# A change to a kernel

A Trainium2 kernel in raw Bass. Each change is traced through the code before it is run; then its result is given, and at the end why.

## The inputs

From the reference program:

~~~python
kernel_name = 'mk_macaron_d1_jaxref_r8_e076c8'
~~~

The reference program's inputs, by name, type and shape:

~~~text
L0_attn_hidden_states: float32 [8, 256, 256]
L0_attn_Wq: float32 [256, 192]
L0_attn_Wk: float32 [256, 192]
L0_attn_Wv: float32 [256, 384]
L0_attn_Wa: float32 [256, 6]
L0_attn_Wb: float32 [256, 6]
L0_attn_Wg: float32 [256, 384]
L0_attn_Wo: float32 [384, 256]
L0_attn_conv_wq: float32 [192, 4]
L0_attn_conv_wk: float32 [192, 4]
L0_attn_conv_wv: float32 [384, 4]
L0_attn_A_log: float32 [6]
L0_attn_dt_bias: float32 [6]
L0_attn_norm_weight: float32 [64]
L0_ffn_gate_w: float32 [8, 256]
L0_ffn_w1: float32 [8, 256, 176]
L0_ffn_w2: float32 [8, 176, 256]
L0_ffn_w3: float32 [8, 256, 176]
L0_ffn_sw1: float32 [256, 176]
L0_ffn_sw2: float32 [176, 256]
L0_ffn_sw3: float32 [256, 176]
~~~

## The kernel

This version passes the check below. Parts that the changes do not touch are left out, as marked.

~~~python
from contextlib import ExitStack
import concourse.bass as bass
from concourse import mybir
ALU = mybir.AluOpType
ACT = mybir.ActivationFunctionType
AX_X = mybir.AxisListType.X
F32 = mybir.dt.float32
F32R = mybir.dt.float32r
BF16 = mybir.dt.bfloat16
P = 128
B, T, D = 8, 256, 256
CH = 32
NQ = P // CH
NG = B // NQ
NC = T // CH
NT = NG * NC
KD = D // P
NP = NT // 2
TOK = NT * P
E, HID = 8, 176
HT = (E * HID + HID + P - 1) // P
HF = HT * P
CHUNK = 512
NCHUNK = TOK // CHUNK
TPC = CHUNK // P
H, DK, DV = 6, 32, 64
QK, VD = H * DK, H * DV
FEAT = 2 * QK + VD
FM = FEAT // P
GAB = VD + 2 * H
KO = VD // P
INST = NT * H
IH = INST // 32
TAPS = 4
PAD = TAPS - 1
EARLY = 2
# ... lines 37 to 48 stand in the diff
    same = p[:, None] // CH == p[None, :] // CH
    c[:, C_ID:C_ID + P] = np.eye(P)
    c[:, C_TRI:C_TRI + P] = same & (p[:, None] <= p[None, :])
    c[:, C_STR:C_STR + P] = same & (p[:, None] > p[None, :])
    c[:, C_BLK:C_BLK + P] = same
    t = np.arange(CH)
    c[:, C_INC:C_INC + CH] = (p % CH)[:, None] <= t[None, :]
# ... lines 56 to 64 stand in the diff
    ctx = ExitStack()
    base = (nc.sbuf_base + 63) // 64 * 64
    room = nc.sbuf_usable_end - base
    def at(name, off, shape, dt=F32):
        size = 2 if dt == BF16 else 4
        n = size
        for s in shape[1:]:
            n *= s
        assert off + n <= room, (name, off + n, room)
        return nc.alloc_sbuf_tensor_at(name, shape, dt, offset=base + off)
    def sem(name):
        return ctx.enter_context(nc.semaphore(name))
    KB = 1024
    xres = at("xres", 0, [P, NT, D])
# ... lines 79 to 88 stand in the diff
    o += 4 * NT * 2
    vareps = at("vareps", o, [P, NT])
    o += 4 * NT
    stdev = at("stdev", o, [P, NT])
    o += 4 * NT
# ... lines 94 to 97 left out
    o += 16 * D
    F = (o + 63) // 64 * 64
    triu = ident[:, C_TRI:C_TRI + P]
    strict = ident[:, C_STR:C_STR + P]
    blocks = ident[:, C_BLK:C_BLK + P]
# ... lines 103 to 108 stand in the diff
    ffn = []
    for f in range(2):
        t = {}
        for n, name in enumerate(["w1h", "w1l", "w3h", "w3l"]):
            t[name] = at(f"{name}_{f}", F + n * WB, [P, KD, HF], F32R)
        for n, name in enumerate(["w2h", "w2l"]):
            t[name] = at(f"{name}_{f}", F + (4 + n) * WB, [P, HT, D], F32R)
        r = F + 6 * WB
        early = r if f == 0 else 16 * KB
        t["r1"] = at(f"r1_{f}", early, [P, KD, HF])
        t["r3"] = at(f"r3_{f}", early + WB, [P, KD, HF])
        t["r2"] = at(f"r2_{f}", r + 2 * WB, [P, HT, D])
        C4 = 4 * CHUNK
        t["s"] = at(f"s_{f}", r, [P, 2, CHUNK])
        t["p"] = at(f"p_{f}", r + 2 * C4, [P, 2, CHUNK])
        t["a"] = at(f"a_{f}", r + 4 * C4, [P, 2, CHUNK])
# ... lines 125 to 142 stand in the diff
            t[name] = at(f"{name}_{f}", r, [P, NT])
# ... lines 144 to 151 stand in the diff
    wgab_r = at("wgab_r", FEND + 4 * KD * FEAT, [P, KD, GAB])
    o = FEND + 4 * KD * FEAT + 4 * KD * GAB
    wo_r = at("wo_r", o, [P, KO, D])
    AEND = o + 4 * KO * D
    woh = at("woh", F, [P, KO, D], F32R)
# ... lines 157 to 163 left out
    wqkvh = at("wqkvh", o, [P, KD, FEAT], F32R)
    wqkvl = at("wqkvl", o + 4 * KD * FEAT, [P, KD, FEAT], F32R)
    o += 8 * KD * FEAT
    wgabh = at("wgabh", o, [P, KD, GAB], F32R)
# ... lines 168 to 202 left out
    ol = at("ol", TL + 4 * SB, [P, NG, KO, P], F32R)
    R = at("R", XN, [P, NG, VD])
    rhsd = at("rhsd", TL, [P, INST, CH])
    ltn = at("ltn", TL, [P, INST, CH])
    sqs = [at("sq0", XN, [P, NT // 2, P]), at("sq1", TL + 4 * TOK, [P, NT // 2, P])]
    ysums = [ysum0, at("ysum1", TL, [P, B, T])] * (FM // 2)
    ysums[FM - 1] = at("ysum5", 40 * KB, [P, B, T])
    o = TL + 5 * SB
    assert o >= AEND and o >= TL + SL
# ... lines 212 to 214 left out
    o += 64
    nwt = at("nwt", o, [P, 1])
    kq = at("kq", 16 * KB, [P, 2, NT, QK])
    X = at("X", 16 * KB, [P, IH, CH, CH])
# ... lines 219 to 236 stand in the diff
        pe.matmul(dst, ll, rh, start=start, stop=False, **kw)
        pe.matmul(dst, lh, rl, start=False, stop=False, **kw)
        return pe.matmul(dst, lh, rh, start=False, stop=stop, **kw)
# ... lines 240 to 251 stand in the diff
            for key, w, sw, sm in (("r1", w1, sw1, "rw1"), ("r3", w3, sw3, "rw3")):
                for k in range(KD):
                    sp.dma_start(t[key][:, k, 0:RT].rearrange("p (e h) -> p e h", e=E),
                                 w[:, k * P:(k + 1) * P, :].rearrange("e p h -> p e h")).then_inc(s[sm], 16)
                    sp.dma_start(t[key][:, k, RT:RT + HID], sw[k * P:(k + 1) * P, :]).then_inc(s[sm], 16)
        def load_gate(f):
            for k in range(KD):
                sp.dma_start(ffn[f]["gr"][:, k, :], gate_w[k * P:(k + 1) * P, :]).then_inc(s["rgate"], 16)
        def load_down(f):
            t = ffn[f]
            n = RT // P
            sp.dma_start(t["r2"][:, 0:n, :],
                         w2.rearrange("e h d -> (e h) d").rearrange("(n p) d -> p n d", p=P)).then_inc(s["rw2"], 16)
# ... lines 265 to 271 stand in the diff
            r = slice(k * P, (k + 1) * P)
            sp.dma_start(wqkv_r[:, k, 0:QK], wq[r, :]).then_inc(s["rattn"], 16)
            sp.dma_start(wqkv_r[:, k, QK:2 * QK], wk[r, :]).then_inc(s["rattn"], 16)
            sp.dma_start(wqkv_r[:, k, 2 * QK:FEAT], wv[r, :]).then_inc(s["rattn"], 16)
            sp.dma_start(wgab_r[:, k, 0:VD], wg[r, :]).then_inc(s["rattn"], 16)
            sp.dma_start(wgab_r[:, k, VD:VD + H], wa[r, :]).then_inc(s["rattn"], 16)
            sp.dma_start(wgab_r[:, k, VD + H:GAB], wb[r, :]).then_inc(s["rattn"], 16)
        sp.dma_start(wo_r[:, :, :], wo.rearrange("(k p) d -> p k d", p=P)).then_inc(s["rattn"], 16)
        row = 0
        for w, rows in ((cwq, QK), (cwk, QK), (cwv, VD)):
            done = 0
            while done < rows:
                m, p0 = divmod(row, P)
                n = min(P - p0, rows - done)
                sp.dma_start(cw[p0:p0 + n, m, :], w[done:done + n, :]).then_inc(s["small_in"], 16)
                done += n
                row += n
        sp.dma_start(alog[:, :], a_log).then_inc(s["small_in"], 16)
# ... lines 290 to 295 stand in the diff
            for q in range(NQ):
                sp.dma_start(tri_out[q, n].rearrange("n s t -> s n t"),
                             ltn[CH * q:CH * q + CH, n, :]).then_inc(s["tri_w"], 16)
        sp.wait_ge(s["tri_w"], 16 * NQ * NG)
        sp.dma_start(X[:, :, :, :].rearrange("p h s t -> p (h s t)"),
                     tri_out.rearrange("q (n h) s t -> (q n) (h s t)", h=IH)).then_inc(s["tri_r"], 16)
        sp.wait_ge(s["inv_ok"], 2)
        sp.dma_start(inv_in.rearrange("q (n h) s t -> (q n) (h s t)", h=IH),
                     U[:, :, :, :].rearrange("p h s t -> p (h s t)")).then_inc(s["inv_w"], 16)
        sp.wait_ge(s["inv_w"], 16)
        for sm, c in (("inv_a", slice(0, EARLY)), ("inv_r", slice(EARLY, NC))):
            for g in range(NG):
                n = slice((g * NC + c.start) * H, (g * NC + c.stop) * H)
                for q in range(NQ):
                    sp.dma_start(tt[CH * q:CH * q + CH, n, :],
                                 inv_in[q, n].rearrange("n s t -> s n t")).then_inc(s[sm], 16)
        load_up(1)
        sp.wait_ge(s["o_ok"], NC)
# ... lines 314 to 333 stand in the diff
                for k in range(KD):
# ... lines 335 to 365 stand in the diff
            with pe.Fori(0, NCHUNK) as i:
                c = bass.ds(i * CHUNK, CHUNK)
                steps = HT * NCHUNK * f + i * HT
                def down(j):
                    pe.wait_ge(s["alo_ok"], steps + j + 2)
                    if j == 0:
                        pe.wait_ge(s["res_ok"], 1 + i + NCHUNK * f)
                    for q in range(TPC):
                        dst = ps[:, 6 + q // 2, (q % 2) * D:(q % 2 + 1) * D]
                        tok = slice(q * P, (q + 1) * P)
                        mm = acc3(pe, dst, t["ahi"][:, j % 3, tok], t["alo"][:, j % 3, tok],
                                  t["w2h"][:, j, :], t["w2l"][:, j, :],
                                  j == 0 and q % 2 == 0, j == HT - 1, skip_group_check=True)
                    mm.then_inc(s["ystep"], 1)
                for j in range(HT):
                    hid = slice(j * P, (j + 1) * P)
                    pe.wait_ge(s["silu_ok"], 1 + steps + max(j - 1, 0))
                    for k in range(KD):
                        mm = acc3(pe, ps[:, j % 2, :], t["w1h"][:, k, hid], t["w1l"][:, k, hid],
                                  xhi[:, k, c], xlo[:, k, c], k == 0, k == KD - 1)
# ... lines 386 to 395 stand in the diff
                down(HT - 1)
        def project():
            pe.wait_ge(s["xlo_ok"], 2 * NP)
            pe.wait_ge(s["attn_lo"], 2)
# ... lines 400 to 406 left out
            def features(m):
                for ch in range(NCHUNK):
                    n = bank()
                    c = slice(ch * CHUNK, (ch + 1) * CHUNK)
                    f = slice(m * P, (m + 1) * P)
                    for k in range(KD):
                        mm = acc3(pe, ps[:, n, :], wqkvh[:, k, f], wqkvl[:, k, f], xhi[:, k, c], xlo[:, k, c],
                                  k == 0, k == KD - 1)
                    mm.then_inc(s["pj_ok"], 1)
            def gate_tiles(r):
                for i in range(4 * r, 4 * r + 4):
                    n = bank()
                    c = slice(i * P, (i + 1) * P)
                    for k in range(KD):
                        mm = acc3(pe, ps[:, n, 0:GAB], xhi[:, k, c], xlo[:, k, c], wgabh[:, k, :], wgabl[:, k, :],
                                  k == 0, k == KD - 1)
                    mm.then_inc(s["pj_ok"], 1)
            def turn(m):
                pe.wait_ge(s["conv_ok"], m + 1)
                for r in range(4):
                    if m > 0:
                        pe.wait_ge(s["tq_ev"], 4 * (m - 1) + r + 1)
                    for i in range(4):
                        g, c = divmod(4 * r + i, NC)
                        mm = pe.transpose(ps[:, 4 + r, i * P:(i + 1) * P],
# ... lines 432 to 445 left out
        def decays():
# ... lines 447 to 449 left out
            for r, m in enumerate((triu, strict, blocks)):
                mm = pe.matmul(ps[:, 0, r * INST:(r + 1) * INST], m, gall, start=True, stop=True)
# ... lines 452 to 461 left out
        def grams(turn):
# ... lines 463 to 466 left out
            for i in range(INST):
# ... lines 468 to 476 left out
                for q in range(NQ):
                    r = slice(CH * q, CH * q + CH)
                    mm = pe.matmul(ps[r, bank, (i % 8) * 2 * CH:(i % 8 + 1) * 2 * CH], kT[r, n, f], kq[r, :, n, f],
# ... lines 480 to 482 left out
        def chunk_steps():
# ... lines 484 to 494 left out
            def predict(c):
                pe.wait_ge(s["S_ok"], c)
                for g, h, r, v in each():
                    mm = pe.matmul(ps[r, g, v], kT[r, g * NC + c, h * DK:(h + 1) * DK], S[r, c % 2, g, v],
                                   start=True, stop=True)
                mm.then_inc(s["r_ok"], 1)
            def within(c):
                for g, h, r, v in each():
                    mm = pe.matmul(ps[r, 4 + g, v], dec[r, (g * NC + c) * H + h, :], dlt[r, g, v],
                                   start=(c == 0 and h == 0), stop=True, skip_group_check=True)
                mm.then_inc(s["o_ok"], 1)
            def turn(c):
                pe.wait_ge(s["on_ok"], c + 1)
                for g in range(NG):
                    if c > 0:
                        pe.wait_ge(s["wo_ev"], NG * (c - 1) + g + 1)
                    for k in range(KO):
                        mm = pe.transpose(ps[:, 6 + g, k * P:(k + 1) * P],
# ... lines 513 to 515 left out
            def deltas(c):
# ... lines 517 to 519 left out
                for g, h, r, v in each():
                    mm = pe.matmul(ps[r, 2 + g, v], tt[r, (g * NC + c) * H + h, :], R[r, g, v],
# ... lines 522 to 528 left out
            def update(c):
                for g, h, r, v in each():
                    mm = pe.matmul(ps[r, g, v], qkv[r, g * NC + c, QK + h * DK:QK + (h + 1) * DK],
                                   dlt[r, g, v], start=True, stop=True)
                mm.then_inc(s["su_ok"], 1)
            def project_out(c):
                for g in range(NG):
                    pe.wait_ge(s["ol_ok"], NG * c + g + 1)
                    for k in range(KO):
                        mm = acc3(pe, ps[:, 6 + g, 0:D], oh[:, g, k, :], ol[:, g, k, :],
# ... lines 539 to 558 left out
        pe.sem_inc(s["ystep"], 1)
# ... lines 560 to 565 left out
        feed_forward(1)
    @block.scalar
    def _(act):
        def layernorm(ph):
# ... lines 570 to 603 stand in the diff
                def high(j):
                    act.wait_ge(s["a_ok"], steps + j + 2)
                    act.wait_ge(s["ystep"], 1 + steps + max(j - 2, 0))
                    act.copy(t["ahi"][:, j % 3, :], t["a"][:, j % 2, :]).then_inc(s["ahi_ok"], 1)
                for j in range(HT):
                    act.wait_ge(s["h_ok"], steps + j + 1)
                    act.wait_ge(s["p_ok"], 1 + steps + max(j - 1, 0))
                    act.activation(t["s"][:, j % 2, :], ps[:, j % 2, :], ACT.Silu).then_inc(s["silu_ok"], 1)
                    if j >= 1:
                        high(j - 1)
                high(HT - 1)
        def project():
            act.wait_ge(s["rattn"], 16 * 13)
            act.wait_ge(s["res_ok"], 1 + NCHUNK)
            act.copy(wqkvh[:, :, :], wqkv_r[:, :, :]).then_inc(s["attn_hi"], 1)
            act.copy(wgabh[:, :, :], wgab_r[:, :, :]).then_inc(s["attn_hi"], 1)
            act.wait_ge(s["wo_sc"], 1)
            act.copy(woh[:, :, :], wo_r[:, :, :]).then_inc(s["wo_sc"], 1)
        def convolve():
            act.wait_ge(s["small_in"], 16 * 11)
# ... lines 624 to 631 left out
            def features(m):
                for ch in range(NCHUNK):
                    n = job[0]
                    job[0] += 1
                    g, half = divmod(ch, 2)
# ... lines 637 to 694 left out
        def chunk_steps():
# ... lines 696 to 702 left out
            def high(c):
                for g in range(NG):
                    act.wait_ge(s["ot_ok"], NG * c + g + 1)
                    if c > 0:
                        act.wait_ge(s["wo_ok"], NG * (c - 1) + g + 1)
                    act.copy(oh[:, g, :, :].rearrange("p k t -> p (k t)"),
                             ps[:, 6 + g, 0:KO * P]).then_inc(s["oh_ok"], 1)
            def deltas(c):
                act.wait_ge(s["d_ok"], c + 1)
                act.copy(dlt[:, :, :], ps[:, 2:4, 0:VD]).then_inc(s["dlt_ok"], 1)
            def deviation(c):
                cs = slice(c * NG * H, (c + 1) * NG * H)
# ... lines 715 to 722 left out
                if c < NC:
                    deltas(c)
                if 0 < c <= NC:
                    deviation(c - 1)
# ... lines 727 to 742 stand in the diff
        def split_weights(f):
            t = ffn[f]
            RT = (E + 1) * HID
            for raw in ("r1", "r3"):
                pool.memset(t[raw][:, :, RT:HF], 0.0).then_inc(s["padz"], 1)
# ... lines 748 to 764 stand in the diff
        def feed_forward(f):
            t = ffn[f]
            pool.wait_ge(s["cT_ok"], 2 * (f + 1))
            with pool.Fori(0, NCHUNK) as i:
                steps = HT * NCHUNK * f + i * HT
                for j in range(HT):
                    pool.wait_ge(s["ahi_ok"], steps + j + 1)
                    pool.tensor_tensor(t["alo"][:, j % 3, :], t["a"][:, j % 2, :],
                                       t["ahi"][:, j % 3, :].bitcast(F32), ALU.subtract).then_inc(s["alo_ok"], 1)
        def attention():
            pool.wait_ge(s["res_ok"], 1 + NCHUNK)
            pool.memset(cb[:, :, :, 0:PAD], 0.0).then_inc(s["cbz"], 1)
            pool.wait_ge(s["attn_hi"], 2)
            pool.tensor_tensor(wqkvl[:, :, :], wqkv_r[:, :, :], wqkvh[:, :, :].bitcast(F32),
                               ALU.subtract).then_inc(s["attn_lo"], 1)
            pool.tensor_tensor(wgabl[:, :, :], wgab_r[:, :, :], wgabh[:, :, :].bitcast(F32),
                               ALU.subtract).then_inc(s["attn_lo"], 1)
            pool.wait_ge(s["wo_sc"], 2)
            pool.tensor_tensor(wol[:, :, :], wo_r[:, :, :], woh[:, :, :].bitcast(F32),
                               ALU.subtract).then_inc(s["wo_sc"], 1)
# ... lines 785 to 788 left out
            pool.tensor_tensor(rhsd[:, :, :], gall.unsqueeze(2).broadcast_to((P, INST, CH)),
                               incl.unsqueeze(1).broadcast_to((P, INST, CH)), ALU.mult).then_inc(s["rhsd_ok"], 1)
            pool.wait_ge(s["cum_ok"], 1 + INST * CH // 512)
            pool.wait_ge(s["dec_ok"], INST * CH // 512)
            pool.tensor_tensor(ltn[:, :, :], dec[:, :, :], nstrict.unsqueeze(1).broadcast_to((P, INST, CH)),
                               ALU.mult).then_inc(s["mask_ok"], 1)
            pool.wait_ge(s["mask_ok"], 1)
            pool.tensor_tensor(dec[:, :, :], dec[:, :, :], incl.unsqueeze(1).broadcast_to((P, INST, CH)),
                               ALU.mult).then_inc(s["mask_ok"], 1)
# ... lines 798 to 812 left out
        def first_rows():
# ... lines 814 to 816 left out
            for c in range(CH - 1):
                rows, cols = min(c + 1, POOL_ROWS), CH - 1 - c
                tmp = tmpP[:, :, 0:rows * cols].rearrange("p h (j i) -> p h j i", j=rows)
                pool.tensor_tensor(tmp, X[:, :, c:c + 1, c + 1:CH].broadcast_to((P, IH, rows, cols)),
                                   U[:, :, 0:rows, c:c + 1].broadcast_to((P, IH, rows, cols)),
                                   ALU.mult).then_inc(s["row_ok"], 1)
# ... lines 823 to 831 left out
        pool.sem_inc(s["alo_ok"], 1)
# ... lines 833 to 836 left out
        pool.wait_ge(s["inv_w"], 16)
# ... lines 838 to 840 left out
    def _(v):
        chain = [0]
        def link(ins):
            chain[0] += 1
            ins.then_inc(s["dch"], 1)
# ... lines 846 to 862 stand in the diff
                if n >= 4:
                    v.wait_ge(s["tr_ok"], NT * ph + n - 3)
                v.tensor_scalar(xn[:, n % 4, :], xres[:, n, :], moments[:, n, 0:1], rstd[:, n:n + 1],
                                ALU.subtract, ALU.mult).then_inc(s["xn_ok"], 1)
            for n in range(4):
                normal(n)
            for m in range(NP):
                v.wait_ge(s["xhi_ok"], NP * ph + m + 1)
                c = slice(m * 2 * P, (m + 1) * 2 * P)
                v.tensor_tensor(xlo[:, :, c], ps[:, m % 4, :].rearrange("p (k t) -> p k t", k=KD),
                                xhi[:, :, c].bitcast(F32), ALU.subtract).then_inc(s["xlo_ok"], 1)
                for n in (2 * m + 4, 2 * m + 5):
                    if n < NT:
# ... lines 876 to 944 stand in the diff
                v.wait_ge(s["tap_ok"], m + 1)
                v.wait_ge(s["cbz"], 1)
                for i in range(1, PAD):
                    link(v.scalar_tensor_tensor(out=ysums[m][:, :, :], in0=cb[:, m % 2, :, i:i + T],
                                                scalar=cw[:, m, i:i + 1], in1=ysums[m][:, :, :],
                                                op0=ALU.mult, op1=ALU.add))
            def last_tap(m):
                if m > 0:
                    v.wait_ge(s["tq_ok"], 4 * m)
                for b in range(B):
                    g, q = divmod(b, NQ)
# ... lines 956 to 961 left out
            def square_sums(m):
                per = P // DK
                for r in range(2):
                    v.wait_ge(s["sq_ok"], 2 * m + r + 1)
                    v.tensor_reduce(ss_qk[:, r * NT // 2:(r + 1) * NT // 2, m * per:(m + 1) * per],
                                    sqs[r][:, :, :].rearrange("p n (h d) -> p n h d", d=DK), AX_X,
                                    ALU.add).then_inc(s["l2_ss"], 1)
            def softplus_in():
                v.wait_ge(s["pj_ev"], (FM - 1) * NCHUNK + NT)
# ... lines 971 to 991 left out
                link(v.scalar_tensor_tensor(out=m_["sp"][:, :, :], in0=m_["z"][:, :, :], scalar=0.0,
                                            in1=m_["lnw"][:, :, :], op0=ALU.max, op1=ALU.add))
# ... lines 994 to 1016 left out
            for r in range(2):
                half = slice(r * NT // 2, (r + 1) * NT // 2)
# ... lines 1019 to 1037 left out
        def triangles():
# ... lines 1039 to 1048 left out
            for c in range(POOL_ROWS, CH - 1):
                rows, cols = c + 1 - POOL_ROWS, CH - 1 - c
                tmp = tmpU[:, :, 0:rows * cols].rearrange("p h (j i) -> p h j i", j=rows)
                mine = slice(POOL_ROWS, c + 1)
# ... lines 1053 to 1059 left out
        def chunk_steps():
# ... lines 1061 to 1063 left out
            def residues(c):
# ... lines 1065 to 1073 left out
                if c < NC - 1:
                    gt = ge[:, 2, :].rearrange("p (n h) -> p n h", h=H)[:, c:NT:NC, :].unsqueeze(3).broadcast_to(
# ... lines 1076 to 1078 left out
            def low(c):
                for g in range(NG):
                    v.wait_ge(s["oh_ok"], NG * c + g + 1)
                    v.tensor_tensor(ol[:, g, :, :].rearrange("p k t -> p (k t)"), ps[:, 6 + g, 0:KO * P],
                                    oh[:, g, :, :].rearrange("p k t -> p (k t)").bitcast(F32),
                                    ALU.subtract).then_inc(s["ol_ok"], 1)
            def mean_square(c):
# ... lines 1086 to 1092 left out
                v.tensor_scalar(rms, rms, 1.0 / DV, EPS, ALU.mult, ALU.add).then_inc(s["ost_ok"], 1)
            def state(c):
# ... lines 1095 to 1097 left out
                else:
                    v.tensor_tensor(S[:, (c + 1) % 2, :, :], tmpS[:, :, :], ps[:, 0:2, 0:VD], ALU.add).then_inc(s["S_ok"], 1)
            def normalize(c):
                ov = qkv[:, c:NT:NC, 2 * QK:FEAT]
                ov4 = ov.rearrange(heads, h=H)
                std = small["ostd"][:, :, :].rearrange(flat)[:, c * NG * H:(c + 1) * NG * H]
                v.wait_ge(s["osd_ok"], c + 1)
                link(v.reciprocal(std, std))
                r4 = std.rearrange("p (g h) -> p g h", g=NG).unsqueeze(3).broadcast_to((P, NG, H, DV))
                link(v.tensor_tensor(ov4, ov4, r4, ALU.mult))
                v.tensor_tensor(ov, ov, silug[:, c:NT:NC, :], ALU.mult).then_inc(s["on_ok"], 1)
            def residual(c):
                for g in range(NG):
# ... lines 1111 to 1119 stand in the diff
                    mean_square(c - 1)
                if c < NC - 1:
                    state(c)
                if 0 < c <= NC:
# ... lines 1124 to 1130 stand in the diff
        feed_forward(0)
        v.wait_ge(s["res_ok"], 1 + NCHUNK)
        v.wait_ge(s["small_in"], 16 * 11)
        v.wait_ge(s["rattn"], 16 * 13)
        v.tensor_scalar(wo_r[:, :, :], wo_r[:, :, :], nwt[:, 0:1], None, ALU.mult).then_inc(s["wo_sc"], 1)
# ... lines 1136 to 1145 left out
def kernel(**inputs):
# ... lines 1147 to 1152 left out
    for name in [f"L0_attn_{n}" for n in _INS] + [f"L0_ffn_{n}" for n in _FFN] + ["constants"]:
# ... lines 1154 to 1162 left out
        args.append(nc.dram_tensor(f"in_{name}_dram", a.shape, _mybir.dt.from_np(a.dtype), kind="ExternalInput").ap())
    args.append(nc.dram_tensor("out_0_dram", (B, T, D), _mybir.dt.float32, kind="ExternalOutput").ap())
# ... lines 1165 to 1167 left out
~~~

## The check

Each version is built for the chip and then run in the instruction-level simulator with its race detector on. The run must end, and the outputs must be finite and agree with the reference within bounds. A version can fail by a data race, a semaphore race, a deadlock, NaN or inf, wrong values, a read of memory that it has not written, or a refusal by the build. The simulator fills memory that was never written with NaN and refuses most reads of bytes that still belong to an earlier tile. The race detector takes semaphore waits and drains, with what follows from them, as order. Queue order serves between TensorE's matmuls and transposes, except in the row-tile case below; on another engine it does not order a compute instruction's write after an earlier compute instruction's read, whatever the distance. It also counts as data races, when nothing orders them, two engines on one PSUM bank and 32-partition quadrant, reads included; two matmuls from different row tiles of one tiling mode into one bank and quadrant; and two Pool instructions in which different Q7 cores both read or both write the same 16 partitions, the cores being counted from each operand's start partition. A wait on an engine's compute instruction covers its earlier compute instructions. Most reads of SBUF or PSUM bytes last written under another tensor's name are refused, padding included.

## Change 1, to the kernel above

~~~diff
--- before.py
+++ after.py
@@ -37,12 +37,26 @@
 POOL_ROWS = 3
 ROUTE = E + 1
 EPS = 1e-5
+RING = 4
+assert (HT - 1) % RING == 0
+def slot(j):
+    return j % RING if j < HT - 1 else RING
+def pieces(j):
+    out, p = [], 0
+    while p < P:
+        e = min((j * P + p) // HID, E)
+        q = P if e == E else min(P, (e + 1) * HID - j * P)
+        out.append((p, q, e))
+        p = q
+    return out
+def arrived(j, upto=None):
+    return 16 * sum(len(pieces(m)) for m in range(HT if upto is None else upto + 1) if slot(m) == slot(j))
 C_ID, C_TRI, C_STR, C_BLK = 0, P, 2 * P, 3 * P
 C_INC = 4 * P
 C_NST = C_INC + CH
 C_TIE = C_NST + CH
-C_SEL = C_TIE + E * E
-C_ALL = C_SEL + HF
+C_THR = C_TIE + E * E
+C_ALL = C_THR + E
 def constants(np):
     c = np.zeros((P, C_ALL), np.float32)
     p = np.arange(P)
@@ -56,9 +70,7 @@
     c[:, C_NST:C_NST + CH] = -1.0 * ((p % CH)[:, None] < t[None, :])
     e = np.arange(E)
     c[:, C_TIE:C_TIE + E * E] = (e[None, :] < e[:, None]).reshape(1, E * E)
-    j = np.arange(HF)
-    for r in range(3 * ROUTE):
-        c[r, C_SEL:C_SEL + HF] = (j // HID == r % ROUTE) & (j < (E + 1) * HID)
+    c[:, C_THR:C_THR + E] = e + 0.5 - (E - 2)
     return c
 def macaron(nc, x, wq, wk, wv, wg, wa, wb, wo, cwq, cwk, cwv, a_log, dt_bias, nw, gate_w,
             w1, w2, w3, sw1, sw2, sw3, consts, out):
@@ -79,10 +91,8 @@
     xhi = at("xhi", 16 * KB, [P, KD, TOK], F32R)
     xlo = at("xlo", 32 * KB, [P, KD, TOK], F32R)
     o = 48 * KB
-    ident = at("ident", o, [P, 4 * P + 2 * CH + E * E])
-    o += 4 * (4 * P + 2 * CH + E * E)
-    identb = at("identb", o, [P, P], BF16)
-    o += 2 * P
+    ident = at("ident", o, [P, C_ALL])
+    o += 4 * C_ALL
     stats = at("stats", o, [P, NT, 6])
     o += 4 * NT * 6
     moments = at("moments", o, [P, NT, 2])
@@ -103,6 +113,7 @@
     incl = ident[:, C_INC:C_INC + CH]
     nstrict = ident[:, C_NST:C_NST + CH]
     tie = ident[:, C_TIE:C_TIE + E * E]
+    places = ident[:, C_THR:C_THR + E]
     WB = 4 * KD * HF
     W2B = 4 * HT * D
     assert WB == W2B
@@ -125,18 +136,16 @@
         t["ahi"] = at(f"ahi_{f}", r + 6 * C4, [P, 3, CHUNK], F32R)
         t["alo"] = at(f"alo_{f}", r + 9 * C4, [P, 3, CHUNK], F32R)
         r += 3 * WB
-        t["sel"] = at(f"sel_{f}", r, [P, HF], BF16)
-        r += 2 * HF
-        t["cT"] = at(f"cT_{f}", r, [P, TOK], BF16)
-        r += 2 * TOK
+        t["cring"] = at(f"cring_{f}", r, [P, RING + 1, CHUNK])
+        r += 4 * (RING + 1) * CHUNK
         t["sT"] = at(f"sT_{f}", r, [P, TOK])
         t["gt"] = at(f"gt_{f}", r, [P, NT, E, E])
-        t["eq"] = at(f"eq_{f}", r + 4 * NT * E * E, [P, NT, E, E])
+        t["cT"] = at(f"cT_{f}", r, [P, TOK])
         r += 4 * TOK
         for name in ["gr", "gh", "gl"]:
             t[name] = at(f"{name}_{f}", r, [P, KD, E], F32 if name == "gr" else F32R)
             r += 4 * KD * E
-        for name in ["sc", "rank", "ss"]:
+        for name in ["sc", "rank", "less", "ss"]:
             t[name] = at(f"{name}_{f}", r, [P, NT, E])
             r += 4 * NT * E
         for name in ["cs", "cr"]:
@@ -144,8 +153,6 @@
             r += 4 * NT
         t["c9"] = at(f"c9_{f}", r, [P, NT, ROUTE])
         r += 4 * NT * ROUTE
-        t["c3"] = at(f"c3_{f}", r, [P, NT, 3 * ROUTE], BF16)
-        r += 2 * NT * 3 * ROUTE
         ffn.append(t)
     FEND = (r + 63) // 64 * 64
     wqkv_r = at("wqkv_r", FEND, [P, KD, FEAT])
@@ -219,18 +226,19 @@
     U = at("U", 16 * KB + SL, [P, IH, CH, CH])
     S = at("S", 42 * KB, [P, 2, NG, VD])
     ps = ctx.enter_context(nc.psum_tensor("ps", [P, 8, 512], F32))
+    comb = [nc.dram_tensor(f"comb_{f}", [ROUTE, TOK], F32, kind="Internal").ap() for f in range(2)]
     tri_out = nc.dram_tensor("tri_out", [NQ, INST, CH, CH], F32, kind="Internal").ap()
     inv_in = nc.dram_tensor("inv_in", [NQ, INST, CH, CH], F32, kind="Internal").ap()
-    names = ("x_in const_in rw1 rw3 rw2 rgate rattn small_in x_out tri_w tri_r inv_w inv_a inv_r "
-             "const_ok w1h_ok w3h_ok w2h_ok w1l_ok w3l_ok w2l_ok wgt_hi wgt_lo attn_hi attn_lo wo_sc "
-             "ln_var ln_sd xn_ok tr_ok xhi_ok xlo_ok "
-             "sc_ok sig_ok scT_ok c3_ok c3T_ok cT_ok "
-             "h_ok uc_ok silu_ok p_ok a_ok ahi_ok alo_ok ystep y_ok res_ok "
+    names = ("x_in0 x_in1 const_in rw1 rw3 rw2 rgate rattn small_in x_out tri_w tri_r inv_w inv_a inv_r "
+             "w1h_ok w3h_ok w2h_ok w1l_ok w3l_ok w2l_ok wgt_hi wgt_lo attn_hi attn_lo wo_sc "
+             "st_ok ln_var ln_sd xn_ok tr_ok xhi_ok xlo_ok "
+             "sc_ok sig_ok scT_ok c9_ok c9T_ok cT_ok comb_w "
+             "h_ok u_ok silu_ok p_ok a_ok ahi_ok alo_ok ystep y_ok res_ok "
              "padz cbz pj_ok pj_ev tap_ok conv_ok sq_ok tq_ok tq_ev dch "
              "l2_ss l2_sd z_ok ez_ok w_ok lnw_ok g_ok cum_ok ge_ok rhsd_ok dec_ok beta_ok kb_ok qk_ok "
              "kT_ok qT_ok mask_ok gm_ok gm_ev gm_n scaled_ok u_init row_ok inv_ok "
              "r_ok R_ok d_ok dlt_ok o_ok o_ev su_ok S_ok ost_ok osd_ok on_ok ot_ok oh_ok ol_ok wo_ok wo_ev kE_ok").split()
-    s = {n: sem(n) for n in names}
+    s = {n: sem(n) for n in names + [f"cr{r}" for r in range(RING + 1)]}
     def gview(r):
         return r.rearrange("p (c b t) -> p c b t", c=TPC, b=NQ)
     def acc3(pe, dst, lh, ll, rh, rl, start, stop, **kw):
@@ -240,12 +248,6 @@
     block = ctx.enter_context(nc.Block())
     @block.sync
     def _(sp):
-        for b in range(B):
-            g, q = divmod(b, NQ)
-            sp.dma_start(xres[CH * q:CH * q + CH, g * NC:(g + 1) * NC, :],
-                         x[b].rearrange("(c t) d -> t c d", t=CH)).then_inc(s["x_in"], 16)
-        sp.dma_start(ident[:, :], consts[:, 0:C_SEL]).then_inc(s["const_in"], 16)
-        sp.dma_start(ffn[0]["sT"][:, 0:HF], consts[:, C_SEL:C_ALL]).then_inc(s["const_in"], 16)
         RT = E * HID
         def load_up(f):
             t = ffn[f]
@@ -265,7 +267,37 @@
             sp.dma_start(t["r2"][:, n, :], sw2[0:P, :]).then_inc(s["rw2"], 16)
             sp.wait_ge(s["padz"], 3 * (f + 1))
             sp.dma_start(t["r2"][0:HID - P, n + 1, :], sw2[P:HID, :]).then_inc(s["rw2"], 16)
+        sp.dma_start(ident[:, :], consts[:, :]).then_inc(s["const_in"], 16)
+        def expert_weights(f):
+            t = ffn[f]
+            def tile(i, j):
+                for p0, p1, e in pieces(j):
+                    sp.dma_start(t["cring"][p0:p1, slot(j), :],
+                                 comb[f][e:e + 1, bass.ds(i * CHUNK, CHUNK)].broadcast_to((p1 - p0, CHUNK))
+                                 ).then_inc(s[f"cr{slot(j)}"], 16)
+            for r in range(2):
+                half = slice(r * TOK // 2, (r + 1) * TOK // 2)
+                sp.wait_ge(s["cT_ok"], 2 * f + r + 1)
+                sp.dma_start(comb[f][:, half], t["cT"][0:ROUTE, half]).then_inc(s["comb_w"], 16)
+            sp.wait_ge(s["comb_w"], 32 * (f + 1))
+            first = list(range(RING)) + [HT - 1]
+            for j in first:
+                tile(0, j)
+            with sp.Fori(0, NCHUNK - 1) as i:
+                for j in range(HT):
+                    sp.wait_ge(s["a_ok"], HT * NCHUNK * f + i * HT + j + 2)
+                    if j < HT - 1 - RING:
+                        tile(i, j + RING)
+                    else:
+                        tile(i + 1, slot(j) if j < HT - 1 else j)
+            for j in range(HT - 1 - RING):
+                sp.wait_ge(s["a_ok"], HT * (NCHUNK * (f + 1) - 1) + j + 2)
+                tile(NCHUNK - 1, j + RING)
         load_gate(0)
+        for b in range(B):
+            g, q = divmod(b, NQ)
+            sp.dma_start(xres[CH * q:CH * q + CH, g * NC:(g + 1) * NC, :],
+                         x[b].rearrange("(c t) d -> t c d", t=CH)).then_inc(s[f"x_in{g}"], 16)
         load_up(0)
         load_down(0)
         for k in range(KD):
@@ -290,6 +322,7 @@
         sp.dma_start(dtb[:, :], dt_bias).then_inc(s["small_in"], 16)
         for r in range(P // DV):
             sp.dma_start(nwt[r * DV:(r + 1) * DV, :], nw).then_inc(s["small_in"], 16)
+        expert_weights(0)
         for g in range(NG):
             n = slice(g * INST // NG, (g + 1) * INST // NG)
             sp.wait_ge(s["gm_ev"], (g + 1) * INST // 8 // NG)
@@ -314,20 +347,35 @@
         load_down(1)
         sp.wait_ge(s["wo_ev"], NT)
         load_gate(1)
-        sp.dma_start(ffn[1]["sT"][:, 0:HF], consts[:, C_SEL:C_ALL]).then_inc(s["const_in"], 16)
-        sp.wait_ge(s["res_ok"], 1 + 2 * NCHUNK)
-        for b in range(B):
-            g, q = divmod(b, NQ)
-            sp.dma_start(out[b].rearrange("(c t) d -> t c d", t=CH),
-                         xres[CH * q:CH * q + CH, g * NC:(g + 1) * NC, :]).then_inc(s["x_out"], 16)
-        sp.wait_ge(s["x_out"], 16 * B)
+        expert_weights(1)
+        for i in range(NCHUNK):
+            sp.wait_ge(s["res_ok"], 1 + NCHUNK + i + 1)
+            g, half = divmod(i, NCHUNK // NG)
+            for q in range(NQ):
+                tok = slice(half * TPC * CH, (half + 1) * TPC * CH)
+                sp.dma_start(out[g * NQ + q, tok].rearrange("(c t) d -> t c d", t=CH),
+                             xres[CH * q:CH * q + CH, i * TPC:(i + 1) * TPC, :]).then_inc(s["x_out"], 16)
+        sp.wait_ge(s["x_out"], 16 * NQ * NCHUNK)
     @block.tensor
     def _(pe):
         def layernorm(ph):
             if ph == 0:
-                pe.wait_ge(s["const_in"], 32)
+                pe.wait_ge(s["const_in"], 16)
+            f, route = divmod(ph, 2)
+            def scores(i):
+                t = ffn[f]
+                if i == 0:
+                    pe.wait_ge(s["wgt_lo"], f + 1)
+                pe.wait_ge(s["xlo_ok"], NP * ph + (i + 1) * TPC // 2)
+                for k in range(KD):
+                    c = slice(i * CHUNK, (i + 1) * CHUNK)
+                    mm = acc3(pe, ps[0:E, 4 + i, :], t["gh"][:, k, :], t["gl"][:, k, :], xhi[:, k, c], xlo[:, k, c],
+                              k == 0, k == KD - 1)
+                mm.then_inc(s["sc_ok"], 1)
             for n in range(NT):
                 m = n // 2
+                if route == 0 and n in (6, 10, 14):
+                    scores((n - 6) // 4)
                 pe.wait_ge(s["xn_ok"], NT * ph + n + 1)
                 if n % 2 == 0 and m >= 4:
                     pe.wait_ge(s["xlo_ok"], NP * ph + m - 3)
@@ -335,31 +383,24 @@
                     mm = pe.transpose(ps[:, m % 4, k * 2 * P + (n % 2) * P:k * 2 * P + (n % 2) * P + P],
                                       xn[:, n % 4, k * P:(k + 1) * P], ident[:, C_ID:C_ID + P])
                 mm.then_inc(s["tr_ok"], 1)
+            if route == 0:
+                scores(NCHUNK - 1)
         def route(f):
             t = ffn[f]
-            ph = 2 * f
-            pe.wait_ge(s["xlo_ok"], NP * (ph + 1))
-            pe.wait_ge(s["wgt_lo"], f + 1)
-            for i in range(NCHUNK):
-                for k in range(KD):
-                    c = slice(i * CHUNK, (i + 1) * CHUNK)
-                    mm = acc3(pe, ps[0:E, i, :], t["gh"][:, k, :], t["gl"][:, k, :], xhi[:, k, c], xlo[:, k, c],
-                              k == 0, k == KD - 1)
-                mm.then_inc(s["sc_ok"], 1)
             pe.wait_ge(s["sig_ok"], NCHUNK * (f + 1))
             for n in range(NT):
-                mm = pe.transpose(ps[:, 4, n * E:(n + 1) * E], t["sT"][0:E, n * P:(n + 1) * P],
+                mm = pe.transpose(ps[:, 0, n * E:(n + 1) * E], t["sT"][0:E, n * P:(n + 1) * P],
                                   ident[0:E, C_ID:C_ID + E])
             mm.then_inc(s["scT_ok"], 1)
-            pe.wait_ge(s["c3_ok"], f + 1)
-            half = NT // 2
+            pe.wait_ge(s["c9_ok"], f + 1)
             for n in range(NT):
-                v = ps[0:3 * ROUTE, 5 + n // half, :].bitcast(BF16)
-                mm = pe.transpose(v[:, (n % half) * P:(n % half + 1) * P], t["c3"][:, n, :], identb[:, :])
-            mm.then_inc(s["c3T_ok"], 1)
+                mm = pe.transpose(ps[0:ROUTE, 4 + n // TPC, (n % TPC) * P:(n % TPC + 1) * P], t["c9"][:, n, :],
+                                  ident[:, C_ID:C_ID + P])
+                if n % (NT // 2) == NT // 2 - 1:
+                    mm.then_inc(s["c9T_ok"], 1)
             pe.wait_ge(s["cT_ok"], 2 * (f + 1))
-            for w in "132":
-                pe.wait_ge(s[f"w{w}l_ok"], f + 1)
+            for w, n in (("1", KD), ("3", 1), ("2", 1)):
+                pe.wait_ge(s[f"w{w}l_ok"], n * (f + 1))
         def feed_forward(f):
             t = ffn[f]
             route(f)
@@ -386,10 +427,9 @@
                     mm.then_inc(s["h_ok"], 1)
                     pe.wait_ge(s["a_ok"], 1 + steps + max(j - 1, 0))
                     for k in range(KD):
-                        acc3(pe, ps[:, 2 + j % 2, :], t["w3h"][:, k, hid], t["w3l"][:, k, hid],
-                             xhi[:, k, c], xlo[:, k, c], k == 0, k == KD - 1)
-                    pe.matmul(ps[:, 4 + j % 2, :], t["sel"][0:3 * ROUTE, hid], t["cT"][0:3 * ROUTE, c],
-                              start=True, stop=True).then_inc(s["uc_ok"], 1)
+                        mm = acc3(pe, ps[:, 2 + j % 2, :], t["w3h"][:, k, hid], t["w3l"][:, k, hid],
+                                  xhi[:, k, c], xlo[:, k, c], k == 0, k == KD - 1)
+                    mm.then_inc(s["u_ok"], 1)
                     if j >= 2:
                         down(j - 2)
                 down(HT - 2)
@@ -570,34 +610,43 @@
             act.wait_ge(s["ln_var"], ph + 1)
             act.activation(stdev[:, :], vareps[:, :], ACT.Sqrt).then_inc(s["ln_sd"], 1)
             if ph == 2:
-                act.wait_ge(s["w1l_ok"], 2)
+                high_part(1, "2")
+                act.wait_ge(s["w1l_ok"], 2 * KD)
                 act.wait_ge(s["w3l_ok"], 2)
             for m in range(NP):
+                if ph == 0 and m in (NP - 3, NP - 2):
+                    high_part(0, "1", m - (NP - 3))
                 act.wait_ge(s["tr_ok"], NT * ph + 2 * m + 2)
                 act.copy(xhi[:, :, m * 2 * P:(m + 1) * 2 * P],
                          ps[:, m % 4, :].rearrange("p (k t) -> p k t", k=KD)).then_inc(s["xhi_ok"], 1)
-        def high_part(f, w):
+                if ph != 1 and m in (3, 5, 7):
+                    sigmoid(ph // 2, (m - 3) // 2)
+            if ph != 1:
+                sigmoid(ph // 2, NCHUNK - 1)
+        def sigmoid(f, i):
+            act.wait_ge(s["sc_ok"], NCHUNK * f + i + 1)
+            act.activation(ffn[f]["sT"][0:E, i * CHUNK:(i + 1) * CHUNK], ps[0:E, 4 + i, :],
+                           ACT.Sigmoid).then_inc(s["sig_ok"], 1)
+        def high_part(f, w, k=None):
             t = ffn[f]
             if f == 1:
                 act.wait_ge(s["wo_ev"], NT)
             act.wait_ge(s["padz"], 3 * (f + 1))
             act.wait_ge(s["rw" + w], (48 if w == "2" else 64) * (f + 1))
-            act.copy(t[f"w{w}h"][:, :, :], t["r" + w][:, :, :]).then_inc(s[f"w{w}h_ok"], 1)
+            part = slice(None) if k is None else slice(k, k + 1)
+            act.copy(t[f"w{w}h"][:, part, :], t["r" + w][:, part, :]).then_inc(s[f"w{w}h_ok"], 1)
         def high_gate(f):
             t = ffn[f]
             act.wait_ge(s["rgate"], 32 * (f + 1))
             act.copy(t["gh"][:, :, :], t["gr"][:, :, :]).then_inc(s["wgt_hi"], 1)
         def feed_forward(f):
             t = ffn[f]
-            for i in range(NCHUNK):
-                act.wait_ge(s["sc_ok"], NCHUNK * f + i + 1)
-                if i == 0:
-                    act.wait_ge(s["const_ok"], 2 + f)
-                act.activation(t["sT"][0:E, i * CHUNK:(i + 1) * CHUNK], ps[0:E, i, :],
-                               ACT.Sigmoid).then_inc(s["sig_ok"], 1)
             if f == 0:
                 high_part(0, "3")
-            high_part(f, "2")
+                high_part(0, "2")
+            act.wait_ge(s["c9T_ok"], 2 * (f + 1))
+            act.copy(t["cT"][0:ROUTE, TOK // 2:TOK],
+                     ps[0:ROUTE, 6:8, :].rearrange("p b t -> p (b t)")).then_inc(s["cT_ok"], 1)
             act.wait_ge(s["cT_ok"], 2 * (f + 1))
             with act.Fori(0, NCHUNK) as i:
                 steps = HT * NCHUNK * f + i * HT
@@ -727,16 +776,16 @@
         act.sem_inc(s["silu_ok"], 1)
         high_gate(0)
         layernorm(0)
-        high_part(0, "1")
         feed_forward(0)
         project()
         layernorm(1)
         convolve()
         chunk_steps()
-        high_part(1, "1")
+        for k in range(KD):
+            high_part(1, "1", k)
         high_part(1, "3")
+        high_gate(1)
         layernorm(2)
-        high_gate(1)
         feed_forward(1)
     @block.gpsimd
     def _(pool):
@@ -748,17 +797,19 @@
             if f == 1:
                 pool.wait_ge(s["o_ok"], NC)
             pool.memset(t["r2"][:, HT - 1, :], 0.0).then_inc(s["padz"], 1)
-            def low(w):
-                pool.wait_ge(s[f"w{w}h_ok"], f + 1)
-                pool.tensor_tensor(t[f"w{w}l"][:, :, :], t["r" + w][:, :, :], t[f"w{w}h"][:, :, :].bitcast(F32),
-                                   ALU.subtract).then_inc(s[f"w{w}l_ok"], 1)
+            def low(w, k=None):
+                pool.wait_ge(s[f"w{w}h_ok"], f + 1 if k is None else KD * f + k + 1)
+                part = slice(None) if k is None else slice(k, k + 1)
+                pool.tensor_tensor(t[f"w{w}l"][:, part, :], t["r" + w][:, part, :],
+                                   t[f"w{w}h"][:, part, :].bitcast(F32), ALU.subtract).then_inc(s[f"w{w}l_ok"], 1)
             def low_gate():
                 pool.wait_ge(s["wgt_hi"], f + 1)
                 pool.tensor_tensor(t["gl"][:, :, :], t["gr"][:, :, :], t["gh"][:, :, :].bitcast(F32),
                                    ALU.subtract).then_inc(s["wgt_lo"], 1)
             if f == 0:
                 low_gate()
-            low("1")
+                low("1", 0)
+            low("1", 1)
             if f == 1:
                 low_gate()
             low("2")
@@ -846,17 +897,19 @@
             v.wait_ge(s["dch"], chain[0])
         def layernorm(ph):
             if ph == 0:
-                v.wait_ge(s["x_in"], 16 * B)
-            for n in range(NT):
-                e = v.bn_stats(stats[:, n, :], xres[:, n, :])
-            link(e)
+                for n in range(NT):
+                    if n % NC == 0:
+                        v.wait_ge(s[f"x_in{n // NC}"], 16 * NQ)
+                    e = v.bn_stats(stats[:, n, :], xres[:, n, :])
+                e.then_inc(s["st_ok"], 1)
+            v.wait_ge(s["st_ok"], (1, 1 + NCHUNK, 1 + NCHUNK + NC)[ph])
             for n in range(NT):
                 e = v.bn_aggr(moments[:, n, :], stats[:, n, :])
             link(e)
             v.tensor_scalar(vareps[:, :], moments[:, :, 1], EPS, None, ALU.add).then_inc(s["ln_var"], 1)
             if ph == 2:
                 low_part(1)
-                v.wait_ge(s["w1l_ok"], 2)
+                v.wait_ge(s["w1l_ok"], 2 * KD)
             v.wait_ge(s["ln_sd"], ph + 1)
             link(v.reciprocal(rstd[:, :], stdev[:, :]))
             def normal(n):
@@ -876,69 +929,68 @@
                         normal(n)
         def low_part(f):
             t = ffn[f]
+            if f == 1:
+                v.wait_ge(s["w1h_ok"], KD + 1)
+                v.tensor_tensor(t["w1l"][:, 0, :], t["r1"][:, 0, :], t["w1h"][:, 0, :].bitcast(F32),
+                                ALU.subtract).then_inc(s["w1l_ok"], 1)
             v.wait_ge(s["w3h_ok"], f + 1)
             v.tensor_tensor(t["w3l"][:, :, :], t["r3"][:, :, :], t["w3h"][:, :, :].bitcast(F32),
                             ALU.subtract).then_inc(s["w3l_ok"], 1)
         def route(f):
             t = ffn[f]
             v.wait_ge(s["scT_ok"], f + 1)
-            link(v.tensor_copy(t["sc"][:, :, :], ps[:, 4, 0:NT * E].rearrange("p (n e) -> p n e", e=E)))
+            link(v.tensor_copy(t["sc"][:, :, :], ps[:, 0, 0:NT * E].rearrange("p (n e) -> p n e", e=E)))
             over = t["sc"][:, :, :].unsqueeze(2).broadcast_to((P, NT, E, E))
             mine = t["sc"][:, :, :].unsqueeze(3).broadcast_to((P, NT, E, E))
-            v.tensor_tensor(t["gt"][:, :, :, :], over, mine, ALU.is_gt)
-            link(v.tensor_tensor(t["eq"][:, :, :, :], over, mine, ALU.is_equal))
-            eqf = t["eq"][:, :, :, :].rearrange("p n a b -> p n (a b)")
-            link(v.tensor_tensor(eqf, eqf, tie.unsqueeze(1).broadcast_to((P, NT, E * E)), ALU.mult))
-            link(v.tensor_tensor(t["gt"][:, :, :, :], t["gt"][:, :, :, :], t["eq"][:, :, :, :], ALU.add))
-            link(v.tensor_reduce(t["rank"][:, :, :], t["gt"][:, :, :, :], AX_X, ALU.add))
-            link(v.tensor_scalar(t["rank"][:, :, :], t["rank"][:, :, :], 1.5, None, ALU.is_lt))
+            link(v.tensor_tensor(t["gt"][:, :, :, :], over, mine, ALU.is_ge))
+            gtf = t["gt"][:, :, :, :].rearrange("p n a b -> p n (a b)")
+            link(v.tensor_tensor(gtf, gtf, tie.unsqueeze(1).broadcast_to((P, NT, E * E)), ALU.mult))
+            v.tensor_reduce(t["rank"][:, :, :], t["gt"][:, :, :, :], AX_X, ALU.add)
+            link(v.tensor_reduce(t["less"][:, :, :], t["gt"][:, :, :, :].rearrange("p n a b -> p n b a"), AX_X,
+                                 ALU.add))
+            link(v.tensor_tensor(t["rank"][:, :, :], t["rank"][:, :, :], t["less"][:, :, :], ALU.subtract))
+            link(v.tensor_tensor(t["rank"][:, :, :], t["rank"][:, :, :],
+                                 places.unsqueeze(1).broadcast_to((P, NT, E)), ALU.is_lt))
             link(v.tensor_tensor(t["ss"][:, :, :], t["rank"][:, :, :], t["sc"][:, :, :], ALU.mult))
             link(v.tensor_reduce(t["cs"][:, :], t["ss"][:, :, :], AX_X, ALU.add))
             link(v.tensor_scalar(t["cs"][:, :], t["cs"][:, :], 1e-20, None, ALU.add))
             link(v.reciprocal(t["cr"][:, :], t["cs"][:, :]))
-            link(v.tensor_scalar(t["cr"][:, :], t["cr"][:, :], 2.5 * 0.5, None, ALU.mult))
             v.memset(t["c9"][:, :, E:ROUTE], 0.5)
-            link(v.tensor_tensor(t["c9"][:, :, 0:E], t["ss"][:, :, :],
-                                 t["cr"][:, :].unsqueeze(2).broadcast_to((P, NT, E)), ALU.mult))
-            for r in range(3):
-                part = t["c3"][:, :, r * ROUTE:(r + 1) * ROUTE]
-                e = v.tensor_copy(part, t["c9"][:, :, :])
-                if r < 2:
-                    link(e)
-                    link(v.tensor_tensor(t["c9"][:, :, :], t["c9"][:, :, :], part, ALU.subtract))
-            e.then_inc(s["c3_ok"], 1)
-            v.wait_ge(s["c3T_ok"], f + 1)
-            for r in range(2):
-                v.tensor_copy(t["cT"][0:3 * ROUTE, r * TOK // 2:(r + 1) * TOK // 2],
-                              ps[0:3 * ROUTE, 5 + r, :].bitcast(BF16)).then_inc(s["cT_ok"], 1)
+            link(v.scalar_tensor_tensor(out=t["c9"][:, :, 0:E], in0=t["ss"][:, :, :], scalar=2.5 * 0.5,
+                                        in1=t["cr"][:, :].unsqueeze(2).broadcast_to((P, NT, E)),
+                                        op0=ALU.mult, op1=ALU.mult))
+            v.sem_inc(s["c9_ok"], 1)
             if f == 0:
                 low_part(0)
+            v.wait_ge(s["c9T_ok"], 2 * f + 1)
+            v.tensor_copy(t["cT"][0:ROUTE, 0:TOK // 2],
+                          ps[0:ROUTE, 4:6, :].rearrange("p b t -> p (b t)")).then_inc(s["cT_ok"], 1)
         def feed_forward(f):
             t = ffn[f]
-            if f == 0:
-                v.wait_ge(s["const_in"], 32)
-                v.tensor_copy(identb[:, :], ident[:, C_ID:C_ID + P]).then_inc(s["const_ok"], 1)
-                v.tensor_copy(t["sel"][0:3 * ROUTE, :], t["sT"][0:3 * ROUTE, 0:HF]).then_inc(s["const_ok"], 1)
-            else:
-                v.wait_ge(s["const_in"], 48)
-                v.tensor_copy(t["sel"][0:3 * ROUTE, :], t["sT"][0:3 * ROUTE, 0:HF]).then_inc(s["const_ok"], 1)
             route(f)
             with v.Fori(0, NCHUNK) as i:
                 steps = HT * NCHUNK * f + i * HT
                 for j in range(HT):
                     v.wait_ge(s["silu_ok"], steps + j + 2)
-                    v.wait_ge(s["uc_ok"], steps + j + 1)
+                    v.wait_ge(s["u_ok"], steps + j + 1)
                     v.wait_ge(s["a_ok"], 1 + steps + max(j - 1, 0))
                     v.tensor_tensor(t["p"][:, j % 2, :], t["s"][:, j % 2, :], ps[:, 2 + j % 2, :],
                                     ALU.mult).then_inc(s["p_ok"], 1)
                     v.wait_ge(s["p_ok"], steps + j + 2)
                     v.wait_ge(s["alo_ok"], 1 + steps + max(j - 1, 0))
-                    v.tensor_tensor(t["a"][:, j % 2, :], t["p"][:, j % 2, :], ps[:, 4 + j % 2, :],
+                    v.wait_ge(s[f"cr{slot(j)}"], arrived(j) * NCHUNK * f + i * arrived(j) + arrived(j, j))
+                    v.tensor_tensor(t["a"][:, j % 2, :], t["p"][:, j % 2, :], t["cring"][:, slot(j), :],
                                     ALU.mult).then_inc(s["a_ok"], 1)
                 v.wait_ge(s["ystep"], 1 + steps + HT)
                 xr = xres[:, bass.ds(i * TPC, TPC), :]
                 v.tensor_tensor(xr, xr, ps[:, 6:8, :].rearrange("p b (q d) -> p (b q) d", d=D),
                                 ALU.add).then_inc(s["res_ok"], 1)
+                if f == 0:
+                    v.wait_ge(s["res_ok"], i + 2)
+                    for q in range(TPC):
+                        e = v.bn_stats(stats[:, bass.ds(i * TPC + q, 1), :].rearrange("p n c -> p (n c)"),
+                                       xres[:, bass.ds(i * TPC + q, 1), :].rearrange("p n d -> p (n d)"))
+                    e.then_inc(s["st_ok"], 1)
         def convolve():
             m_ = small
             def taps(m):
@@ -1111,9 +1163,17 @@
                     n = g * NC + c
                     v.wait_ge(s["wo_ok"], NG * c + g + 1)
                     v.tensor_tensor(xres[:, n, :], xres[:, n, :], ps[:, 6 + g, 0:D], ALU.add).then_inc(s["wo_ev"], 1)
+            def statistics(c):
+                v.wait_ge(s["wo_ev"], NG * (c + 1))
+                for g in range(NG):
+                    n = g * NC + c
+                    e = v.bn_stats(stats[:, n, :], xres[:, n, :])
+                e.then_inc(s["st_ok"], 1)
             for c in range(NC + 2):
                 if c < NC:
                     residues(c)
+                if c >= 3:
+                    statistics(c - 3)
                 if c >= 2:
                     low(c - 2)
                 if 0 < c <= NC:
@@ -1124,7 +1184,7 @@
                     normalize(c - 1)
                 if c >= 2:
                     residual(c - 2)
-            v.wait_ge(s["wo_ev"], NT)
+            statistics(NC - 1)
         for n in ("p_ok", "a_ok", "res_ok"):
             v.sem_inc(s[n], 1)
         layernorm(0)
~~~

### Trace

**Step 1, hunks in order.**
- Constants: RING, `slot`, `pieces`, `arrived`; C_SEL goes, C_THR comes (C_ALL 648).
- Allocation: `ident` takes all constants, `identb` goes. `sel` and bf16 `cT` give way to `cring` [P,5,512]. fp32 `cT` now shares bytes with `sT` and `gt`. `less` added, `eq` and `c3` gone.
- DRAM `comb_0` and `comb_1`; semaphores x_in0/1, st_ok, c9_ok, c9T_ok, comb_w, u_ok, cr0..cr4.
- Sync: constants first, `expert_weights(f)`, output per chunk.
- Tensor: `scores` inside layernorm into banks 4..7, transposes of `sT` to bank 0, of `c9` to banks 4..7; selection matmul gone.
- Scalar: sigmoid inside layernorm, w1 split per k, Scalar copies the second half of `cT`.
- Pool: `low("1", k)`.
- Vector: bn_stats spread out, new ranking, first half of `cT`, `cring` operand.

**Step 2, the ring by hand.** HT = 1711//128 = 13, NT = 16, TOK = 2048, NCHUNK = 4. (13-1)%4 = 0, so the assert holds. Expert boundaries at multiples of 176 give piece counts for j = 0..12 of 1,2,2,1,2,2,2,1,2,2,1,1,1. `arrived` is therefore 80, 96, 80, 48, 16 for slots 0..4.
First trip: tiles 0..3 and 12 are issued. At j = 0 the Sync queue waits `a_ok` for 2, which is the initial 1 plus the product for j = 0, then issues tile 4 into slot 0. At j = 8 it issues tile(i+1, 0), and at j = 12 tile(i+1, 12). The last chunk runs j = 0..7 and issues tiles 4..11. Vector waits cr0 for 16 at j = 0, 48 at j = 4, 80 at j = 8, and 96 at j = 0 of chunk 1. A slot's next group is issued only after `a_ok` of its last reader, so only one group per semaphore is in flight and each wait asks for the full total. This part is sound.

**Step 3, can the moved scores deadlock?** `scores(0)` at n = 6 needs xlo_ok 2, which needs transposes 0..3 only; wgt_lo needs `high_gate(0)` and rgate, both independent of it. Scalar's `sigmoid(0)` after m = 3 needs sc_ok 1, and Tensor passed that point before transpose 7. The pairs at n = 10 and m = 5, and at n = 14 and m = 7, follow the same pattern, and the last score needs xlo_ok 8. No cycle appears.

**Step 4, PSUM banks.** Layernorm uses banks 0..3, scores 4..7. Bank 0 is reused by the `sT` transposes after sig_ok 4, which implies xlo_ok 8, so its readers are finished. Banks 4..7 are reused by the `c9` transposes after the sigmoids. Vector reads `4:6` after c9T_ok 1 while Tensor writes 6 and 7; Scalar reads `6:8` after 2. Banks stay disjoint.

**Step 5, weight splits.** For f = 0, Pool increments w1l_ok twice. For f = 1, Vector does k = 0 (after w1h_ok 3) and Pool k = 1 (after 4), each adding one. Waiters ask for 2*KD = 4, the total, so the order of the two does not matter. Scalar's xhi write over r1_1 and r3_1 waits for both w1l_ok and w3l_ok.

**Step 6, ranking.** gt holds s_b >= s_a for b < a. The row sum minus the column sum is the true rank minus (7-e), and the threshold e + 0.5 - 6 turns the test into rank < 1.5. The top two are selected, with ties as before. The c9 signal `v.sem_inc(s["c9_ok"], 1)` follows a `link`, which waits on the last writer; that covers the memset as well.

**Step 7, statistics.** st_ok reaches 1, then 1+4, then 1+4+8, matching the tuple. Each bn_stats waits on the residual it reads (`res_ok` at i+2, `wo_ev` at NG*(c+1)). Closed.

**Step 8, who fills `cT`, and what does the Sync queue wait for?** Writers:
Vector: `v.wait_ge(s["c9T_ok"], 2 * f + 1)`, then `t["cT"][0:ROUTE, 0:TOK // 2]` with `cT_ok` +1.
Scalar: `act.wait_ge(s["c9T_ok"], 2 * (f + 1))`, then `t["cT"][0:ROUTE, TOK // 2:TOK]` with `cT_ok` +1.
Reader: `sp.wait_ge(s["cT_ok"], 2 * f + r + 1)`, then a DMA of half r.
For f = 0, r = 0 the wait is cT_ok >= 1, and the DMA reads columns 0..1023, which are Vector's half. Does anything make Vector's increment the first? Scalar's copy depends on Tensor's second c9T_ok and not on Vector's copy. Tensor goes from n = 7 to n = 15 with no wait on Vector. Vector also runs `low_part(0)`, a subtract over 2*1664 elements, between the c9_ok signal and its own copy, so it may well be late. The overview page of the Trainium skill says engines run in parallel and synchronize only through semaphores.
So Scalar's increment can bring cT_ok to 1 while half 0 is unwritten. The DMA would then read bytes last written as `gt`. For f = 1 the wait for 3 has the same ambiguity, without the `low_part` delay.

**Step 9, do later waits hide this?** Tensor, Scalar and `r = 1` wait for the total, 2*(f+1), which is sound. Only the r = 0 wait is a partial count over two unordered engines. The `comb_w` wait comes after the read and cannot repair it. Nothing printed orders Scalar's copy after Vector's.

**Step 10, build and space.** The ffn block grows by 2816 + 512 - 864 bytes, less 224 from the constants, about 2.2 KiB. The assert `o >= AEND` rests on TL, whose line is left out, so no total can be formed. New operands are SBUF or PSUM on engines that may use them, and DMA touches only SBUF and DRAM.

**Step 11, weighing.** The ring, the banks and the splits hold. The fault is the `cT_ok` wait at r = 0, which two unordered increments can meet, whatever the timing. A data race on `cT` half 0, or a refused read of `gt` bytes, would be its consequence on the schedules where Scalar is first. The forecast is that the detector reports a semaphore race on `cT_ok`.

Verdict before the run: it fails with a semaphore race (chance of passing: 7 in 100).

### Result

The version failed with a semaphore race.

~~~text
SemaphoreRace: SP (I-223) waits for semaphore $138 cT_ok >= 1, which can be met by DVE (I-5651) (incremented it to 1) and also by Activation (I-4603) (incremented it to 2): on hardware the wait may pass after either.
~~~

## Trying a fix

Step 8 found this fault: the wait `cT_ok >= 1` on SP (r = 0, f = 0) can be met by DVE, which fills half 0, or by Activation. The repair orders Scalar's increment after Vector's in each `f`, keeping both halves' separate DMAs. `w1l_ok` waits ask only for totals.

~~~diff
--- before.py
+++ after.py
@@ -646,4 +646,5 @@
                 high_part(0, "2")
             act.wait_ge(s["c9T_ok"], 2 * (f + 1))
+            act.wait_ge(s["cT_ok"], 2 * f + 1)
             act.copy(t["cT"][0:ROUTE, TOK // 2:TOK],
                      ps[0:ROUTE, 6:8, :].rearrange("p b t -> p (b t)")).then_inc(s["cT_ok"], 1)
~~~

Scalar can now add to `cT_ok` only after Vector, so counts 1 and 3 mean half 0, and an uncounted increment follows the counted one. No cycle arises: Vector's copy needs `w3h_ok`, which Scalar raises earlier, and Tensor's first `c9T_ok`. Counts and space stay the same. The remaining risk is a fault hidden behind the first, in the dynamic ring DMAs, the shared `cT` bytes or the space total, which rests on left-out lines. Chance of passing: 85 in 100.

The patched version passed the check.

The pass confirms that ordering Scalar's increment after Vector's closes the partial wait; the patched version was not run on a chip. This cures the fault. It gives up the overlap of the two copies into `cT`: Scalar's copy now waits for Vector's, though their columns and banks differ. A wait for the total on the Sync queue would also close it, giving up the early first DMA instead.

## Why change 1 failed

A wait for a count names no writer: where each increment adds 1, as on `cT_ok` here, an increment it does not count is safe only when ordered after the wait or after the counted increments. Step 8 and the try applied this rightly. Before the change Vector made both increments in its own order, and the printed consumer waited for the total.

A chip would be exposed (not run). With Scalar first, the DMA could copy leftover `gt` bytes into `comb[f]` as expert weights.

The trace in hindsight. Steps 8 and 9 decided it, and both hold: the first set the increments beside the r = 0 wait, the second found no later wait that repairs it. Recounted: piece counts give 80, 96, 80, 48 and 16; the growth is 2816 + 512 - 864 - 224 = 2240 bytes; `st_ok` targets are 1, 5 and 13. In the failing run Vector came first, and the checker objected to the possibility alone. The patched version passed with the ring, score, ranking and split lines untouched, which agrees with steps 2, 3, 5 and 6. Step 10 left the space total open because TL's line is left out; the build succeeded.

To carry over. When a change moves half of a job to another engine but keeps one shared semaphore, check every wait below the total: if unordered engines increment it, a partial count does not say which half is ready.
